# A change to a kernel

A Trainium2 kernel in raw Bass. Each change is traced through the code before it is run; then its result is given, and at the end why.

## The inputs

From the reference program:

~~~python
kernel_name = 'mk_adj_resnorm_d2_adj_r2_01cb90'
~~~

The reference program's inputs, by name, type and shape:

~~~text
x: float32 [128, 128, 128]
adj: float32 [128, 128]
L0_gnn_W1: float32 [256, 128]
L0_gnn_b1: float32 [256]
L0_gnn_g1: float32 [256]
L0_gnn_be1: float32 [256]
L0_gnn_W2: float32 [128, 256]
L0_gnn_b2: float32 [128]
L0_gnn_g2: float32 [128]
L0_gnn_be2: float32 [128]
L1_gnn_Wg0: float32 [128, 128]
L1_gnn_bg0: float32 [128]
L1_gnn_Wg1: float32 [128, 128]
L1_gnn_bg1: float32 [128]
L1_gnn_Wih: float32 [4, 512, 128]
L1_gnn_Whh: float32 [4, 512, 128]
L1_gnn_bih: float32 [4, 512]
L1_gnn_bhh: float32 [4, 512]
~~~

## The kernel

This version passes the check below. Parts that the changes do not touch are left out, as marked.

~~~python
from contextlib import ExitStack
from dataclasses import dataclass
import numpy as np
import concourse.bass as bass
from concourse import mybir
ALU = mybir.AluOpType
ACT = mybir.ActivationFunctionType
AX_X = mybir.AxisListType.X
F32 = mybir.dt.float32
F16 = mybir.dt.float16
P = 128
BANK = 512
CB = BANK // P
GB = 2 * CB
EPS = 1e-5
W_SCALE = 16.0
AGG_SCALE = 16.0
I, F, G, O = range(4)
T_TILE = 16
@dataclass(frozen=True)
class Unit:
    p: int
    tile: int
    s: int
    @property
    def first(self):
        return self.s == 0
    @property
    def last(self):
        return self.s == self.p - 1
    @property
    def kept(self):
        return self.p == 4 and self.last
    @property
    def windows(self):
        return min(CB, P // self.p - CB * self.tile)
    @property
    def cols(self):
        return BANK if self.p == 1 else self.windows * P
    @property
    def gates(self):
        return (G, I, O) if self.first else (G, I, F, O)
    @property
    def blocked(self):
        return self.p == 1 and self.tile >= N_GROUPED
    def times(self):
        t0 = self.p * CB * self.tile + self.s
        return slice(t0, t0 + self.p * (self.windows - 1) + 1, self.p)
def sources(u):
    if u.p == 2:
        return [Unit(1, N_GROUPED + (8 * u.tile + 7) // 32, 0)]
    if u.p == 3:
        return [Unit(2, k, 1) for k in range(12 * u.tile // 8, min(12 * u.tile + 11, 125) // 8 + 1)]
    if u.p == 4:
        return [Unit(2, k, 1) for k in (2 * u.tile, 2 * u.tile + 1)] + [
            Unit(3, k, 2) for k in range(16 * u.tile // 12, min((16 * u.tile + 15) // 12, 10) + 1)]
    return []
N_EARLY, N_GROUPED = 2 * 16, 28
# ... lines 59 to 70 left out
def late_units():
    order = [Unit(*(int(k) for k in word.split("."))) for word in LATE.split()]
    done = {Unit(1, n, 0) for n in range(N_EARLY)}
# ... lines 74 to 82 left out
UNITS = [Unit(1, n, 0) for n in range(N_EARLY)] + late_units()
NUMBER = {u: n for n, u in enumerate(UNITS)}
GATE0 = [sum(len(u.gates) for u in UNITS[:n]) for n in range(len(UNITS) + 1)]
# ... lines 86 to 91 left out
def halves_through(n):
    return HALVES0[n + 1]
def gate_bank(q):
    return q % EARLY_RING if q < GATE0[N_GROUPED] else (q - GATE0[N_GROUPED]) % LATE_RING
def gate_before(q):
    first = GATE0[N_GROUPED]
    if q < first + EARLY_RING:
        return q - EARLY_RING
    return q - LATE_RING if q >= first + LATE_RING else -1
LN_PIECES = [(0, 0, 4), (0, 4, 8)] + [(g, 0, 8) for g in range(1, 16)]
# ... lines 102 to 107 stand in the diff
    def put(table, n, piece):
        table.setdefault(min(n, end), []).append(piece)
# ... lines 110 to 121 stand in the diff
            at = max(at, free)
            while at in fixed:
                at += 1
            places.append((at, (tile, r)))
            free = at + 1
    for at, piece in sorted(places):
        if piece[1] == 3:
            put(turns, at, piece)
        put(stats, at + 1, piece)
        if piece[1] >= 2:
            put(moments, at + 1, (piece[0], 0 if piece[1] == 2 else 3))
    return moves, lands, turns, stats, moments
MOVES, LANDS, TURNS, STATS, MOMENTS = ln_slots()
def in_order(table):
    return [piece for n in sorted(table) for piece in table[n]]
# ... lines 137 to 145 stand in the diff
                       Wg0, bg0, Wg1, bg1, Wih, Whh, bih, bhh, out):
    B = x.shape[0]
    H1 = W1.shape[0] // P
    CHUNKS = B // CB
    GROUPS = B // GB
    GCOLS = GB * P
    PERIODS = Wih.shape[0]
    NG = 4 * PERIODS
    TILES = P // T_TILE
    assert x.shape[1:] == (P, P) and H1 == 2 and B == P and GROUPS == 16 and PERIODS == 4
# ... lines 156 to 158 left out
    with ExitStack() as ctx:
        def sb(name, shape, dt=F32):
            return ctx.enter_context(nc.sbuf_tensor(name, shape, dt))
        def sem(name):
            return ctx.enter_context(nc.semaphore(name))
        ident = sb("ident", [P, P])
        ident16 = sb("ident16", [P, P], F16)
        ones = sb("ones", [P, P])
        minus_half = sb("minus_half", [P, 16])
# ... lines 168 to 172 left out
        w1T = sb("w1T", [P, 2, H1 * P], F16)
        w2T = sb("w2T", [P, H1, P])
        wg0_sb = sb("wg0_sb", [P, P])
        wg1_sb = sb("wg1_sb", [P, P])
        vec = sb("vec", [P, P])
        gate_bias = sb("gate_bias", [P, NG])
        small = sb("small", [P, 16])
# ... lines 180 to 186 stand in the diff
        st2 = sb("st2", [P, CHUNKS, 6])
        mean_var = sb("mean_var", [P, 3, 2])
        bn_scale = sb("bn_scale", [P, 3])
        bn_shift = sb("bn_shift", [P, 3])
# ... lines 191 to 196 stand in the diff
        aggT = ring[:, 2, :].bitcast(F16).rearrange("p (k s n) -> p k s n", k=2, s=2)
        res = [ring[:, k, :].rearrange("p (b n) -> p b n", b=GB) for k in range(4)]
        h0T, u1 = (ring[:, k, :].rearrange("p (b n) -> p b n", b=GB) for k in (4, 5))
        x1_tile = [half.rearrange("p k (t n) -> p (k t) n", n=P) for half in
                   [ring[:, 2 * k:2 * k + 2, :] for k in range(3)] + [slots[:, 10 + 2 * k:12 + 2 * k, :] for k in range(3)]]
        X1_RING = len(x1_tile)
        def z_slot(g):
            return slots[:, g, :].rearrange("p (b n) -> p b n", b=GB)
        def gnn16(g):
            return slots[:, g, :].bitcast(F16).rearrange("p (s h n) -> p s h n", s=2, h=2)
        last_gnn16 = slots[:, GROUPS - 2:GROUPS, :].bitcast(F16).rearrange("p g (s h n) -> p g s h n", s=2, h=2)
        cell_bufs, hid_bufs = {}, {}
        for n, (p, k) in enumerate((p, k) for p, count in CELLS.items() for k in range(count)):
            cell_bufs[p, k] = slots[:, n // 2, n % 2 * BANK:(n % 2 + 1) * BANK]
            hid_bufs[p, k] = slots[:, 5 + n // 2, n % 2 * BANK:(n % 2 + 1) * BANK].bitcast(F16)\
                .rearrange("p (s n) -> p s n", s=2)
        work = sb("work", [P, 10, BANK])
        acts = work[:, 0:8, :].rearrange("p (k g) n -> p k g n", k=2)
# ... lines 215 to 220 stand in the diff
        w12_rows = blocks[:, 28:32, :]
        vec_rows = blocks[:, 32, :]
        bg1_rows = blocks[:, 33, :]
        assert 2 * NG - 4 <= 28
        VB1, VG1, VBE1, VB2, VG2, VBE2, VIH, VHH, VBG0 = 0, 2, 4, 6, 7, 8, 9, 9 + NG, 9 + 2 * NG
# ... lines 226 to 228 left out
        W_BANK = (6, 7, 0, 1, 0, 1, 2)
# ... lines 230 to 236 left out
        end_mv = sb("end_mv", [P, TILES, 5, 4 * CB])
        ps = ctx.enter_context(nc.psum_tensor("ps", [P, 8, BANK], F32))
        OUT = (2, 3, 4, 5)
        U0, Z, H0, U1, GNN = (3, 4), (5, 6), (7, 3), (4, 5), (6, 7)
        TURN = 6
        N_BLOCKED_GROUP = GROUPS - 2
        ld_adj, ld_w12, ld_wg, ld_vec, ld_bg = (
            sem(f"ld_{n}") for n in ("adj", "w12", "wg", "vec", "bg"))
        ld_lstm = [sem(f"ld_lstm{job}") for job in range(W_JOBS)]
        consts_done, prep_pe, prep_dve, dinv_done = (
            sem(n) for n in ("consts_done", "prep_pe", "prep_dve", "dinv_done"))
        w_turned, w_hi_done, w_lo_done = sem("w_turned"), sem("w_hi_done"), sem("w_lo_done")
        x_loaded = [sem(f"x_loaded{k}") for k in range(4)]
        agg_summed, agg_hi_done, agg_lo_done = sem("agg_summed"), sem("agg_hi_done"), sem("agg_lo_done")
# ... lines 251 to 256 stand in the diff
        x1_spilled = [sem(f"x1_spilled{k}") for k in range(4)]
        z_ready, z_turned, y_ready, y_stats, ln_var, ln_step, ln_rstd, ln_offset, x1_ready = (
            sem(n) for n in ("z_ready", "z_turned", "y_ready", "y_stats", "ln_var", "ln_step", "ln_rstd",
                             "ln_offset", "x1_ready"))
        u0_summed, u0_copied = sem("u0_summed"), sem("u0_copied")
        h0_summed, h0_copied = sem("h0_summed"), sem("h0_copied")
        u1_summed, u1_copied = sem("u1_summed"), sem("u1_copied")
        gnn_summed, gnn_hi_done, gnn_lo_done = sem("gnn_summed"), sem("gnn_hi_done"), sem("gnn_lo_done")
        gate_summed, gate_done, cell_part, cell_done, tanh_done, hid_done, hi_done, lo_done = (
            sem(n) for n in ("gate_summed", "gate_done", "cell_part", "cell_done", "tanh_done", "hid_done",
                             "hi_done", "lo_done"))
        x1_loaded = [sem(f"x1_loaded{k}") for k in range(X1_RING)]
        h_moved = [sem(f"h_moved{s}") for s in range(2)]
        h_added = sem("h_added")
        h_turned, end_added, end_stats_done, end_step, end_var, end_rstd, end_scaled, tail_scaled = (
            sem(n) for n in ("h_turned", "end_added", "end_stats_done", "end_step", "end_var", "end_rstd",
                             "end_scaled", "tail_scaled"))
        out_written = [sem(f"out_written{k}") for k in range(X1_RING)]
# ... lines 275 to 278 left out
        def wait(eng, semaphore, count):
            if not isinstance(count, int) or count > 0:
                eng.wait_ge(semaphore, count)
# ... lines 282 to 316 left out
        def _(sp):
# ... lines 318 to 336 left out
            def load_weights(job):
                rows = Wih[job] if job < PERIODS else Whh[job - PERIODS + 1]
# ... lines 339 to 344 left out
            def load_residual(g):
                sp.dma_start(res[g % 4], x_rows[:, g * GB:(g + 1) * GB, :]).then_inc(res_loaded[g % 4], 16)
            def spill(g):
                sp.wait_ge(x1_ready, pieces_through(g))
                sp.dma_start(x1_rows[:, g * GB:(g + 1) * GB, :], res[g % 4]).then_inc(x1_spilled[g % 4], 16)
            sp.wait_ge(chan_summed, H1 * CHUNKS)
            for g in range(4):
                load_residual(g)
            for g in range(GROUPS):
                spill(g)
                if 2 <= g < GROUPS - 2:
                    sp.wait_ge(x1_spilled[(g - 2) % 4], 16 * ((g - 2) // 4 + 1))
                    sp.wait_ge(u0_summed, 2 * (g - 1))
                    load_residual(g + 2)
            def load_x1(tile):
                sp.dma_start(x1_tile[tile % X1_RING], x1_dram[:, tile * T_TILE:(tile + 1) * T_TILE, :])\
                    .then_inc(x1_loaded[tile % X1_RING], 16)
            for k in range(4):
                sp.wait_ge(x1_spilled[k], 16 * (GROUPS // 4))
            sp.wait_ge(gnn_summed, 2 * GROUPS)
            sp.wait_ge(gate_done, GATE0[N_EARLY])
            for tile in range(X1_RING):
                load_x1(tile)
# ... lines 368 to 386 stand in the diff
                        "b (m r) d -> b m r d", r=4)[:, :, rows, :],
                    x1_tile[tile % X1_RING].rearrange("p (m r) d -> p m r d", r=4)[:, :, rows, :])\
                    .then_inc(out_written[tile % X1_RING], 16)
                if piece[1] == 3 and tile + X1_RING < TILES:
                    sp.wait_ge(out_written[tile % X1_RING], 32 * (tile // X1_RING + 1))
                    load_x1(tile + X1_RING)
            for n in range(N_EARLY, len(UNITS) + OUT_DELAY):
                for tile in MOVES.get(n, ()):
                    move_rows(tile)
                for piece in MOMENTS.get(n - OUT_DELAY, ()):
                    write_rows(piece)
            for k in range(X1_RING):
                sp.wait_ge(out_written[k], 32 * len(range(k, TILES, X1_RING)))
        @block.gpsimd
        def _(pool):
            nc.gpsimd.memset(vec_rows, 0.0).then_inc(consts_done, 1)
            nc.gpsimd.memset(ident[:], 0.0).then_inc(consts_done, 1)
            nc.gpsimd.memset(ident16[:], 0.0).then_inc(consts_done, 1)
            nc.gpsimd.memset(ones[:], 1.0).then_inc(consts_done, 1)
            nc.gpsimd.memset(minus_half[:], -0.5).then_inc(consts_done, 1)
            nc.gpsimd.memset(small[:], 0.0).then_inc(consts_done, 1)
            pool.wait_ge(consts_done, 6)
            for m in (ident, ident16):
                nc.gpsimd.affine_select(out=m[:], in_=m[:], compare_op=ALU.not_equal, fill=1.0, base=0,
                                        pattern=[[-1, P]], channel_multiplier=1).then_inc(consts_done, 1)
            pool.wait_ge(prep_dve, DEG_STEP)
            nc.gpsimd.tensor_tensor(small[:, 4:5], small[:, 3:4], minus_half[:, 0:1], ALU.pow)\
                .then_inc(dinv_done, 1)
# ... lines 415 to 424 stand in the diff
                nc.gpsimd.tensor_tensor(mv[:, 4, b0:b1], mv[:, 3, b0:b1], minus_half[:, 0:b1 - b0], ALU.pow)\
                    .then_inc(ln_rstd, 1)
                pool.wait_ge(ln_step, 4 * (n + 1))
                pool.wait_ge(ln_rstd, n + 1)
                if n < N_SCALARE:
                    nc.gpsimd.tensor_tensor(mv[:, 2, b0:b1], mv[:, 1, b0:b1], mv[:, 4, b0:b1], ALU.mult)\
                        .then_inc(ln_offset, 1)
                    continue
                if n == N_SCALARE:
                    pool.wait_ge(x1_ready, n)
                for b in range(GB):
                    row = res[g % 4][:, b, :]
                    last = nc.gpsimd.tensor_scalar(row, row, mv[:, 1, b:b + 1], mv[:, 4, b:b + 1],
                                                   ALU.subtract, ALU.mult)
                last.then_inc(x1_ready, 1)
            def add_rows(tile):
                n = MOVE_ORDER.index(tile)
                rows = first_rows(x1_tile[tile % X1_RING])
                pool.wait_ge(x1_loaded[tile % X1_RING], 16 * (tile // X1_RING + 1))
# ... lines 444 to 450 stand in the diff
                cols = slice(rows.start * CB, rows.stop * CB)
                mv = end_mv[:, tile, :, :]
# ... lines 453 to 459 stand in the diff
                for r in rows:
                    for m in range(CB):
                        row = x1_tile[tile % X1_RING][:, 4 * m + r, :]
                        k = r * CB + m
                        last = nc.gpsimd.tensor_scalar(row, row, mv[:, 1, k:k + 1], mv[:, 4, k:k + 1],
                                                       ALU.subtract, ALU.mult)
                last.then_inc(end_scaled, 1)
            for n in range(N_EARLY, len(UNITS)):
                for tile in LANDS.get(n, ()):
# ... lines 469 to 472 left out
        def _(pe):
            def keep_busy(bank, times):
                for _ in range(times):
                    nc.tensor.matmul(ps[:, bank, 0:P], ones[:], ones[:], start=True, stop=True)
# ... lines 477 to 480 left out
            nc.tensor.transpose(ps[:, 0, 0:P], adj_n[:], ident[:]).then_inc(prep_pe, 1)
            keep_busy(3, 2)
            pe.wait_ge(ld_w12, 32)
            for j in range(4):
                last = nc.tensor.transpose(ps[:, 7, j * P:(j + 1) * P], w12_rows[:, j, :], ident[:])
            last.then_inc(prep_pe, 1)
            keep_busy(3, 3)
            pe.wait_ge(prep_dve, SCALED_STEP)
            nc.tensor.transpose(ps[:, 4, 0:P], tmp_pp[:], ident[:]).then_inc(prep_pe, 1)
            def aggregate(c):
                pe.wait_ge(x_loaded[c % 4], 16 * (c // 4 + 1))
                wait(pe, agg_lo_done, c - 1)
                for b in range(CB):
# ... lines 494 to 512 stand in the diff
                    last = nc.tensor.transpose(ps[:, W_BANK[job], j * P:(j + 1) * P],
                                               lstm_rows[:, job * 4 + j, :], ident[:])
                last.then_inc(w_turned, 1)
            keep_busy(3, 1)
# ... lines 517 to 519 left out
            nc.tensor.transpose(ps[:, 6, 0:P], vec_rows, ident[:]).then_inc(prep_pe, 1)
            nc.tensor.matmul(ps[:, 5, 0:P], ones[:], adjT[:], start=True, stop=True).then_inc(prep_pe, 1)
            pe.wait_ge(prep_dve, W1T_STEP)
            for c in range(CHUNKS):
                if c == 1:
                    pe.wait_ge(prep_dve, RS_STEP)
                if c + 1 < CHUNKS:
# ... lines 527 to 531 left out
                    nc.tensor.matmul(ps[:, 6, 0:P], minus_c[:, 0, :], wg1_sb[:], start=True, stop=True)\
                        .then_inc(prep_pe, 1)
            pe.wait_ge(prep_dve, PREP_STEPS)
            pe.wait_ge(agg_lo_done, CHUNKS)
# ... lines 536 to 551 stand in the diff
                turn_weights(job)
            keep_busy(H0[0], 12)
            def lstm_unit(n):
                u = UNITS[n]
                before = None if u.first else Unit(u.p, u.tile, u.s - 1)
                x_hi, x_lo = unit_input(u, 0), unit_input(u, 1)
                if before:
                    h_hi, h_lo = unit_output(before, 0), unit_output(before, 1)
# ... lines 560 to 562 left out
                def acc(j):
                    return gate_columns(ps[:, gate_bank(GATE0[n] + j), :], u)
                def high_inputs(j):
                    wait(pe, gate_done, gate_before(GATE0[n] + j) + 1)
# ... lines 567 to 573 left out
                def low_inputs(j):
                    last = nc.tensor.matmul(acc(j), weights(wih, j)[0], x_lo, start=False, stop=u.first)
# ... lines 576 to 607 left out
            def blocked_group(n, g):
# ... lines 609 to 613 left out
                hi, lo = (unit_input(u, part)[:, g, :, :] for part in range(2))
# ... lines 615 to 620 left out
                for j in range(len(u.gates)):
                    last = nc.tensor.matmul(gate(j), weights(j, 0), lo, start=False, stop=True)
                    if g == 1:
                        last.then_inc(gate_summed, 1)
            def turn_z(g, busy=(0, 0)):
                for h in range(2):
# ... lines 627 to 632 left out
                    for b in range(CB):
                        last = nc.tensor.transpose(ps[:, Z[h], b * P:(b + 1) * P], z_slot(g)[:, h * CB + b, :],
# ... lines 635 to 637 left out
            def mix_u0(g):
                for h in range(2):
                    pe.wait_ge(x1_ready, 1 + h if g == 0 else pieces_through(g))
                    wait(pe, h0_copied if h == 0 else u1_copied, 2 * g if h == 0 else 2 * g - 1)
                    for b in range(CB):
                        last = nc.tensor.matmul(ps[:, U0[h], b * P:(b + 1) * P], res[g % 4][:, h * CB + b, :],
# ... lines 644 to 647 left out
            def layer_h0(g):
                for h in range(2):
                    pe.wait_ge(u0_copied, 2 * g + h + 1)
                    if h == 0:
                        wait(pe, gnn_lo_done, 2 * g)
                    nc.tensor.matmul(ps[:, H0[h], :], wg0_sb[:], z_slot(g)[:, h * CB:(h + 1) * CB, :].rearrange(
                        "p b n -> p (b n)"), start=True, stop=True).then_inc(h0_summed, 1)
            def layer_u1(g):
                for h in range(2):
                    pe.wait_ge(h0_copied, 2 * g + h + 1)
                    if h == 1:
                        wait(pe, y_ready, 2 * min(g + 2, GROUPS - 1) + 1)
                    for b in range(CB):
                        last = nc.tensor.matmul(ps[:, U1[h], b * P:(b + 1) * P], h0T[:, h * CB + b, :],
                                                wg1_sb[:], start=True, stop=True)
                    last.then_inc(u1_summed, 1)
            def mix_gnn(g):
                for h in range(2):
                    pe.wait_ge(u1_copied, 2 * g + h + 1)
                    if h == 0:
                        wait(pe, y_ready, 2 * min(g + 2, GROUPS - 1) + 2)
                    by_time = ps[:, GNN[h], :].rearrange("p (n b) -> p n b", b=CB)
                    for b in range(CB):
                        last = nc.tensor.matmul(by_time[:, :, b], u1[:, h * CB + b, :], adjT[:],
                                                start=True, stop=True)
                    last.then_inc(gnn_summed, 1)
            def turn_h(tile):
                n = TURN_ORDER.index((tile, 3))
                last = NUMBER[Unit(4, tile, 3)]
                pe.wait_ge(hid_done, last + 1)
                wait(pe, end_added, n - 1)
                for m in range(CB):
                    done = nc.tensor.transpose(ps[:, TURN + n % 2, m * P:(m + 1) * P],
                                               acts[:, last % 2, O, m * P:(m + 1) * P], ident[:])
                done.then_inc(h_turned, 1)
            pe.wait_ge(out_stored, CHUNKS)
            turn_z(0, busy=(0, 2))
            turn_z(1, busy=(6, 6))
            for g in range(GROUPS):
                mix_u0(g)
# ... lines 688 to 701 left out
            for n in (N_GROUPED, N_GROUPED + 1):
                blocked_group(n, 1)
            for n in range(N_GROUPED + 2, N_EARLY):
                lstm_unit(n)
            for n in range(N_EARLY, len(UNITS)):
                lstm_unit(n)
                for tile, _ in TURNS.get(n, ()):
                    turn_h(tile)
        @block.scalar
        def _(act):
            act.wait_ge(consts_done, 6)
            nc.scalar.activation(act_warm[:], ones[:, 0:1], ACT.Sigmoid)
            def agg_hi(c):
                act.wait_ge(agg_summed, c + 1)
                wait(act, chan_summed, H1 * (c - 1))
                nc.scalar.activation(aggT[:, c % 2, 0, :], ps[:, c % 2, :], ACT.Copy).then_inc(agg_hi_done, 1)
            def store_channels(c):
                for h in range(H1):
                    act.wait_ge(chan_summed, H1 * c + h + 1)
                    nc.scalar.activation(store[:, h, c * BANK:(c + 1) * BANK], ps[:, 2 + 2 * (c % 2) + h, :],
                                         ACT.Identity, bias=vec[:, VB1 + h:VB1 + h + 1],
                                         scale=1.0 / (AGG_SCALE * W_SCALE))\
                        .then_inc(chan_stored, 1)
            def weights_hi(job):
                act.wait_ge(w_turned, job + 1)
                nc.scalar.activation(split_weights(job)[:, 0, :], ps[:, W_BANK[job], :], ACT.Copy,
                                     scale=W_SCALE).then_inc(w_hi_done, 1)
            agg_hi(0)
            act.wait_ge(prep_dve, VEC_STEP)
            for c in range(CHUNKS):
                if c + 1 < CHUNKS:
                    agg_hi(c + 1)
# ... lines 734 to 749 stand in the diff
            def gates(n, js=range(4)):
                u = UNITS[n]
                for j, gate in enumerate(u.gates):
                    if j not in js:
                        continue
                    q = GATE0[n] + j
                    act.wait_ge(gate_summed, q + 1)
                    if j == 0 and n >= 2:
                        before = UNITS[n - 2]
                        if before.kept:
                            act.wait_ge(h_turned, TURN_ORDER.index((before.tile, 3)) + 1)
                        else:
                            act.wait_ge(lo_done, halves_through(n - 2))
                    row = 4 * (u.p - 1) + gate
                    nc.scalar.activation(acts[:, n % 2, gate, 0:u.cols], ps[:, gate_bank(q), 0:u.cols],
                                         ACT.Tanh if gate == G else ACT.Sigmoid,
                                         bias=gate_bias[:, row:row + 1], scale=1.0 / W_SCALE)\
# ... lines 767 to 771 left out
            def affine_z(g, cols=slice(0, GCOLS)):
                z = slots[:, g, cols]
                nc.scalar.activation(z, z, ACT.Identity, bias=bn_shift[:, H1:H1 + 1],
                                     scale=bn_scale[:, H1:H1 + 1]).then_inc(z_ready, 1)
            def x1_scale(n):
                g, b0, b1 = LN_PIECES[n]
                act.wait_ge(ln_offset, n + 1)
                for b in range(b0, b1):
                    row = res[g % 4][:, b, :]
                    last = nc.scalar.activation(row, row, ACT.Identity, bias=ln_mv[:, g % 2, 2, b:b + 1],
                                                scale=ln_mv[:, g % 2, 4, b:b + 1])
# ... lines 783 to 825 left out
        def _(dve):
# ... lines 827 to 857 left out
            def agg_lo(c):
                dve.wait_ge(agg_hi_done, c + 1)
                nc.vector.tensor_tensor(aggT[:, c % 2, 1, :], ps[:, c % 2, :], aggT[:, c % 2, 0, :], ALU.subtract)\
                    .then_inc(agg_lo_done, 1)
# ... lines 862 to 870 left out
            for b in range(CB):
                step(nc.vector.tensor_scalar(minus_c[:, b, :], row_sums[:], vec[:, VBG0:VBG0 + 1], -1.0,
                                             ALU.mult, ALU.mult))
            assert steps[0] == MINUS_C_STEP
            step(nc.vector.tensor_tensor(gate_bias[:], vec[:, VIH:VIH + NG], vec[:, VHH:VHH + NG], ALU.add))
            def u1_biases():
                dve.wait_ge(ld_bg, 16)
                dve.wait_ge(prep_pe, 6)
# ... lines 879 to 888 stand in the diff
                nc.vector.scalar_tensor_tensor(parts[:, 1, :], ps[:, W_BANK[job], :], W_SCALE, parts[:, 0, :],
                                               ALU.mult, ALU.subtract).then_inc(w_lo_done, 1)
# ... lines 891 to 902 stand in the diff
                dve.wait_ge(bn_step, 2 * k + 1)
                nc.vector.tensor_tensor(bn_shift[:, cols], mean_var[:, k, 0:1], bn_scale[:, cols], ALU.mult)\
                    .then_inc(bn_step, 1)
# ... lines 906 to 917 stand in the diff
            def store_out(c):
                nc.vector.tensor_scalar(store[:, 0, c * BANK:(c + 1) * BANK], ps[:, OUT[c % 4], :],
# ... lines 920 to 927 stand in the diff
                    weights_lo(W_LO_AT.index(c))
            dve.wait_ge(bn_moments, H1 + 1)
            nc.vector.tensor_tensor(mean_var[:, H1, 0:1], mean_var[:, H1, 0:1], vec[:, VB2:VB2 + 1], ALU.add)\
                .then_inc(out_mean, 1)
            dve.wait_ge(out_mean, 1)
            batch_norm(H1, VG2, VBE2)
            for job in range(W_FIRST, W_JOBS - 1):
                weights_lo(job)
            def cell(n):
                u = UNITS[n]
                i, f, gg = (acts[:, n % 2, gate, 0:u.cols] for gate in (I, F, G))
                dve.wait_ge(gate_done, GATE0[n] + 2)
                if u.first:
                    nc.vector.tensor_tensor(unit_cell(n), i, gg, ALU.mult).then_inc(cell_done, 1)
                    return
                c = unit_cell(n)
                nc.vector.tensor_tensor(gg, i, gg, ALU.mult).then_inc(cell_part, 1)
                dve.wait_ge(gate_done, GATE0[n] + 3)
                nc.vector.tensor_tensor(c, f, c, ALU.mult).then_inc(cell_part, 1)
                dve.wait_ge(cell_part, 2 * PART0[n] + 2)
                nc.vector.tensor_tensor(c, gg, c, ALU.add).then_inc(cell_done, 1)
# ... lines 949 to 968 left out
            def moments(stats, mv, steps, steps_before, var_done, sign=1.0):
                (even, even_m2), (odd, odd_m2) = ((stats[:, :, k], stats[:, :, k + 1]) for k in (1, 4))
                diff, mean, m2, var = (mv[:, k, :] for k in range(4))
# ... lines 972 to 976 left out
                nc.vector.scalar_tensor_tensor(var, diff, 0.25, diff, ALU.mult, ALU.mult).then_inc(steps, 1)
                dve.wait_ge(steps, steps_before + 4)
                nc.vector.scalar_tensor_tensor(var, m2, 1.0 / P, var, ALU.mult, ALU.add).then_inc(var_done, 1)
            def x1_moments(n):
                g, b0, b1 = LN_PIECES[n]
                dve.wait_ge(y_ready, 2 * g + b1 // CB)
                for b in range(b0, b1):
                    nc.vector.bn_stats(ln_stats[:, b, :], res[g % 4][:, b, :]).then_inc(y_stats, 1)
# ... lines 985 to 989 left out
            def relu_h0(g, h):
                dve.wait_ge(h0_summed, 2 * g + h + 1)
                nc.vector.tensor_tensor(h0T[:, h * CB:(h + 1) * CB, :].rearrange("p b n -> p (b n)"), ps[:, H0[h], :],
                                        turned[:, 0:BANK], ALU.max).then_inc(h0_copied, 1)
            def bias_u1(g, h):
                dve.wait_ge(u1_summed, 2 * g + h + 1)
                nc.vector.tensor_tensor(u1[:, h * CB:(h + 1) * CB, :].rearrange("p b n -> p (b n)"), ps[:, U1[h], :],
                                        turned[:, BANK:2 * BANK], ALU.add).then_inc(u1_copied, 1)
            def gnn_lo(g):
                for h in range(2):
                    dve.wait_ge(gnn_hi_done, 2 * g + h + 1)
                    nc.vector.scalar_tensor_tensor(gnn16(g)[:, 1, h, :], ps[:, GNN[h], :], 0.0,
                                                   gnn16(g)[:, 0, h, :], ALU.max, ALU.subtract)\
                        .then_inc(gnn_lo_done, 1)
            def end_add(tile):
                n = TURN_ORDER.index((tile, 3))
                rows = x1_tile[tile % X1_RING].rearrange("p (m r) d -> p r m d", r=4)[:, 3, :, :]
                dve.wait_ge(h_turned, n + 1)
                dve.wait_ge(x1_loaded[tile % X1_RING], 16 * (tile // X1_RING + 1))
                nc.vector.tensor_tensor(rows, ps[:, TURN + n % 2, :].rearrange("p (m d) -> p m d", m=CB), rows,
                                        ALU.add).then_inc(end_added, 1)
            def end_row_stats(tile, r):
                rows = x1_tile[tile % X1_RING].rearrange("p (m r) d -> p r m d", r=4)[:, r, :, :]
                if r == 3:
                    dve.wait_ge(end_added, TURN_ORDER.index((tile, r)) + 1)
                else:
                    dve.wait_ge(h_added, 32 * (MOVE_ORDER.index(tile) + 1))
                for m in range(CB):
                    nc.vector.bn_stats(end_stats[:, tile % 2, r, m, :], rows[:, m, :]).then_inc(end_stats_done, 1)
            def end_moments(piece):
                n = MOMENT_ORDER.index(piece)
                tile, rows = piece[0], moment_rows(piece)
                dve.wait_ge(end_stats_done, CB * (STAT_ORDER.index((tile, rows.stop - 1)) + 1))
# ... lines 1023 to 1040 stand in the diff
            x1_moments(1)
            residual(1, 0)
            residual(1, 1)
            x1_moments(2)
# ... lines 1045 to 1070 left out
            end = len(UNITS) - 1
            for n in range(N_GROUPED, len(UNITS)):
                delayed = n > N_GROUPED and not needs_before(n)
                if n > N_GROUPED and not delayed:
                    hidden_lo(n - 1)
                cell(n)
                if delayed and not UNITS[n - 1].kept:
                    hidden_lo(n - 1)
                if n < end:
                    for tile, r in STATS.get(n, ()):
                        if r == 3:
                            end_add(tile)
# ... lines 1083 to 1088 stand in the diff
                hidden(n)
                if not UNITS[n].kept:
                    hidden_hi(n)
            for tile, r in STATS[end]:
                if (tile, r) == STATS[end][-1]:
                    end_add(tile)
                end_row_stats(tile, r)
# ... lines 1096 to 1103 stand in the diff
W1T_STEP = 13
VEC_STEP = 14
RS_STEP = 17
MINUS_C_STEP = 21
# ... lines 1108 to 1112 left out
def kernel(**inputs):
# ... lines 1114 to 1119 left out
    for name in _INS:
        a = _np.ascontiguousarray(inputs[name])
        arrays[f"in_{name}_dram"] = a
        args.append(nc.dram_tensor(f"in_{name}_dram", a.shape, _mybir.dt.from_np(a.dtype), kind="ExternalInput").ap())
    for i, (shape, dtype) in enumerate(_OUTS):
        dt = _mybir.dt.from_np(_np.dtype(dtype))
        args.append(nc.dram_tensor(f"out_{i}_dram", shape, dt, kind="ExternalOutput").ap())
# ... lines 1127 to 1130 left out
~~~

## The check

Each version is built for the chip and then run in the instruction-level simulator with its race detector on. The run must end, and the outputs must be finite and agree with the reference within bounds. A version can fail by a data race, a semaphore race, a deadlock, NaN or inf, wrong values, a read of memory that it has not written, or a refusal by the build. The simulator fills memory that was never written with NaN and refuses most reads of bytes that still belong to an earlier tile.

## Change 1, to the kernel above

~~~diff
--- before.py
+++ after.py
@@ -102,6 +102,9 @@
 N_SCALARE = 3
 def pieces_through(g):
     return g + 2
+ROW_BUFFERS = (0, 0, 0, 0, 0, 1, 0, 1)
+ROWS_ADDED = 6
+LAST_OF_FIRST_ROWS = max(n for n, u in enumerate(UNITS) if u.p > 1 and u.times().start < 12)
 def ln_slots():
     moves, lands, turns, stats, moments = {}, {}, {}, {}, {}
     end = len(UNITS) - 1
@@ -110,12 +113,15 @@
     fixed = {}
     for tile in range(P // T_TILE):
         fixed[NUMBER[Unit(4, tile, 3)] + 1] = tile
-    wanted = []
+    wanted, added, start = [], {}, 0
     for tile in range(P // T_TILE):
         written = max(NUMBER[v] for v in sources(Unit(4, tile, 0)))
-        put(moves, written + 1, tile)
-        put(lands, written + 3, tile)
-        wanted.append((max(written + 7, NUMBER[Unit(4, tile, 0)]), tile))
+        start = max(written + 1, start + 3, added.get(ROW_BUFFERS[tile], 0),
+                    LAST_OF_FIRST_ROWS + 2 if ROW_BUFFERS[tile] == 1 else 0)
+        added[ROW_BUFFERS[tile]] = start + ROWS_ADDED
+        put(moves, start, tile)
+        put(lands, start + 2, tile)
+        wanted.append((start + ROWS_ADDED, tile))
     places, free = [(at, (tile, 3)) for at, tile in fixed.items()], 0
     for at, tile in sorted(wanted):
         for r in range(3):
@@ -137,9 +143,10 @@
 MOVE_ORDER, TURN_ORDER, STAT_ORDER, MOMENT_ORDER = (in_order(t) for t in (MOVES, TURNS, STATS, MOMENTS))
 assert MOVE_ORDER == in_order(LANDS)
 OUT_DELAY = 4
+BY_VECTOR = [(6, 0)] + MOMENTS[len(UNITS) - 1]
+POOLED = [piece for piece in MOMENT_ORDER if piece not in BY_VECTOR]
+SCALES = {max(n for n in STATS if (6, 2) in STATS[n]) + 2 + r: (6, r) for r in range(3)}
 TAIL = MOMENTS[len(UNITS) - 1]
-N_TAIL = len(TAIL)
-N_POOLED = len(MOMENT_ORDER) - N_TAIL
 def moment_rows(piece):
     return range(0, 3) if piece[1] == 0 else range(3, 4)
 def resnorm_gnn_kernel(nc, x, adj, W1, b1, g1, be1, W2, b2, g2, be2,
@@ -180,7 +187,6 @@
         row_sums = sb("row_sums", [P, P])
         turned = sb("turned", [P, 3 * BANK])
         minus_c, u1_bias = (turned[:, k * BANK:(k + 1) * BANK].rearrange("p (b n) -> p b n", b=CB) for k in range(2))
-        h_rows = turned[:].bitcast(F16).rearrange("p (s k d) -> p s k d", s=2, d=P)
         wih = sb("wih", [P, 2, NG * P], F16)
         whh = sb("whh", [P, 2, (NG - 4) * P], F16)
         st1 = sb("st1", [P, H1, CHUNKS, 6])
@@ -191,6 +197,7 @@
         bn_rstd = sb("bn_rstd", [P, 3])
         store = sb("store", [P, H1, B * P])
         hist = store[:, 1, :].bitcast(F16).rearrange("p (s t b) -> p s t b", s=2, b=B)
+        h_rows = turned[:].bitcast(F16).rearrange("p (s k d) -> p s k d", s=2, d=P), hist[:, :, 0:12, :]
         slots = store[:, 0, :].rearrange("p (k n) -> p k n", n=GCOLS)
         ring = sb("ring", [P, 6, GCOLS])
         x_in = ring[:, 0:2, :].rearrange("p k (j n) -> p (k j) n", n=BANK)
@@ -215,6 +222,9 @@
         relu1 = [ring[:, k, :].rearrange("p (h n) -> p h n", h=H1) for k in (4, 5)] + \
             [work[:, k:k + H1, :] for k in (0, H1)]
         RELUS = 4
+        LEAD = 3
+        RELU_ORDER = [(c, 0) for c in range(LEAD)] + [(c, 1) for c in range(LEAD)] + \
+            [(c, h) for c in range(LEAD, CHUNKS) for h in range(H1)]
         tanh_c = work[:, 8:10, :]
         blocks = work[:, :, :].rearrange("p k (j n) -> p (k j) n", n=P)
         lstm_rows = blocks[:, 0:2 * NG - 4, :]
@@ -251,6 +261,7 @@
         chan_summed, chan_stored, chan_stats = sem("chan_summed"), sem("chan_stored"), sem("chan_stats")
         bn_moments, bn_rstd_done, bn_step, bn_ready, out_mean = (
             sem("bn_moments"), sem("bn_rstd_done"), sem("bn_step"), sem("bn_ready"), sem("out_mean"))
+        eps_added = sem("eps_added")
         relu_done, out_summed, out_stored, out_stats = (
             sem("relu_done"), sem("out_summed"), sem("out_stored"), sem("out_stats"))
         res_loaded = [sem(f"res_loaded{k}") for k in range(4)]
@@ -368,19 +379,23 @@
             def move_rows(tile):
                 n = MOVE_ORDER.index(tile)
                 sp.wait_ge(lo_done, halves_through(max(NUMBER[v] for v in sources(Unit(4, tile, 0)))))
-                wait(sp, h_added, 32 * n)
+                before = [k for k in range(n) if ROW_BUFFERS[MOVE_ORDER[k]] == ROW_BUFFERS[tile]]
+                if before:
+                    sp.wait_ge(h_added, 32 * (before[-1] + 1))
+                elif ROW_BUFFERS[tile] == 1:
+                    sp.wait_ge(h_added, 32)
+                    sp.wait_ge(gate_summed, GATE0[LAST_OF_FIRST_ROWS + 1])
                 for s in range(2):
                     for m in range(CB):
                         t = tile * T_TILE + 4 * m
-                        sp.dma_start(h_rows[:, s, 3 * m:3 * m + 3, :],
+                        sp.dma_start(h_rows[ROW_BUFFERS[tile]][:, s, 3 * m:3 * m + 3, :],
                                      hist[:, s, t:t + 3, :].rearrange("p t b -> p (t b)"),
                                      transpose=True).then_inc(h_moved[s], 16)
             def write_rows(piece):
-                n = MOMENT_ORDER.index(piece)
-                if n < N_POOLED:
-                    sp.wait_ge(end_scaled, n + 1)
+                if piece in BY_VECTOR:
+                    sp.wait_ge(tail_scaled, BY_VECTOR.index(piece) + 1)
                 else:
-                    sp.wait_ge(tail_scaled, n - N_POOLED + 1)
+                    sp.wait_ge(end_scaled, POOLED.index(piece) + 1)
                 tile, rows = piece[0], slice(moment_rows(piece).start, moment_rows(piece).stop)
                 sp.dma_start(
                     out[:, tile * T_TILE:(tile + 1) * T_TILE, :].rearrange(
@@ -415,10 +430,7 @@
             for k in range(H1 + 1):
                 rstd = bn_rstd[:, k:k + 1]
                 pool.wait_ge(bn_moments, k + 1)
-                nc.gpsimd.tensor_scalar(rstd, mean_var[:, k, 1:2], EPS, 1.0, ALU.add, ALU.mult)\
-                    .then_inc(bn_rstd_done, 1)
-                pool.wait_ge(bn_rstd_done, 2 * k + 1)
-                nc.gpsimd.tensor_tensor(rstd, rstd, minus_half[:, 0:1], ALU.pow).then_inc(bn_rstd_done, 1)
+                nc.gpsimd.tensor_tensor(rstd, mean_var[:, k, 1:2], minus_half[:, 0:1], ALU.pow).then_inc(bn_rstd_done, 1)
             for n, (g, b0, b1) in enumerate(LN_PIECES):
                 mv = ln_mv[:, g % 2, :, :]
                 pool.wait_ge(ln_var, n + 1)
@@ -444,7 +456,7 @@
                 for s in range(2):
                     pool.wait_ge(h_moved[s], 16 * CB * (n + 1))
                     wait(pool, h_added, 16 * (2 * n + s))
-                    nc.gpsimd.dma_start(rows, h_rows[:, s, :, :].rearrange("p (m r) d -> p m (r d)", r=3), accum_op=ALU.add).then_inc(h_added, 16)
+                    nc.gpsimd.dma_start(rows, h_rows[ROW_BUFFERS[tile]][:, s, :, :].rearrange("p (m r) d -> p m (r d)", r=3), accum_op=ALU.add).then_inc(h_added, 16)
             def scale_rows(piece):
                 n = MOMENT_ORDER.index(piece)
                 tile, rows = piece[0], moment_rows(piece)
@@ -453,7 +465,7 @@
                 pool.wait_ge(end_var, n + 1)
                 nc.gpsimd.tensor_tensor(mv[:, 4, cols], mv[:, 3, cols], minus_half[:, 0:CB * len(rows)], ALU.pow)\
                     .then_inc(end_rstd, 1)
-                if n >= N_POOLED:
+                if piece in BY_VECTOR:
                     return
                 pool.wait_ge(end_step, 4 * (n + 1))
                 pool.wait_ge(end_rstd, n + 1)
@@ -494,19 +506,24 @@
                     last = nc.tensor.matmul(ps[:, c % 2, b * P:(b + 1) * P], x_in[:, c % 4, b * P:(b + 1) * P],
                                             ahatT[:], start=True, stop=True)
                 last.then_inc(agg_summed, 1)
+            def low(c, h):
+                pe.wait_ge(agg_lo_done, c + 1)
+                nc.tensor.matmul(ps[:, 2 + 2 * (c % 2) + h, :], w1T[:, 0, h * P:(h + 1) * P], aggT[:, c % 2, 1, :],
+                                 start=False, stop=True).then_inc(chan_summed, 1)
             def channels(c):
                 pe.wait_ge(agg_hi_done, c + 1)
                 wait(pe, chan_stored, H1 * (c - 1))
                 acc = [ps[:, 2 + 2 * (c % 2) + h, :] for h in range(H1)]
-                hi, lo = aggT[:, c % 2, 0, :], aggT[:, c % 2, 1, :]
+                hi = aggT[:, c % 2, 0, :]
                 for h in range(H1):
                     cols = slice(h * P, (h + 1) * P)
                     nc.tensor.matmul(acc[h], w1T[:, 0, cols], hi, start=True, stop=False)
                     nc.tensor.matmul(acc[h], w1T[:, 1, cols], hi, start=False, stop=False)
-                pe.wait_ge(agg_lo_done, c + 1)
-                for h in range(H1):
-                    nc.tensor.matmul(acc[h], w1T[:, 0, h * P:(h + 1) * P], lo, start=False, stop=True)\
-                        .then_inc(chan_summed, 1)
+                    if c == CHUNKS - 1:
+                        low(c, h)
+                if c < CHUNKS - 1:
+                    for h in range(H1):
+                        low(c, h)
             def turn_weights(job):
                 pe.wait_ge(ld_lstm[job], 16)
                 for j in range(4):
@@ -536,16 +553,17 @@
             for job in range(W_FIRST):
                 turn_weights(job)
             pe.wait_ge(chan_stored, H1 * (CHUNKS - 1))
-            keep_busy(OUT[0], 15)
-            def second_layer(c):
-                wait(pe, out_stored, c + 1 - len(OUT))
-                for h in range(H1):
-                    pe.wait_ge(relu_done, H1 * c + h + 1)
-                    last = nc.tensor.matmul(ps[:, OUT[c % 4], :], w2T[:, h, :], relu1[c % RELUS][:, h, :],
-                                            start=(h == 0), stop=(h == H1 - 1))
-                last.then_inc(out_summed, 1)
-            for c in range(CHUNKS):
-                second_layer(c)
+            keep_busy(OUT[0], 11)
+            def second_layer(c, h):
+                if h == 0:
+                    wait(pe, out_stored, c + 1 - len(OUT))
+                pe.wait_ge(relu_done, RELU_ORDER.index((c, h)) + 1)
+                last = nc.tensor.matmul(ps[:, OUT[c % 4], :], w2T[:, h, :], relu1[c % RELUS][:, h, :],
+                                        start=(h == 0), stop=(h == H1 - 1))
+                if h == H1 - 1:
+                    last.then_inc(out_summed, 1)
+            for c, h in RELU_ORDER:
+                second_layer(c, h)
             pe.wait_ge(w_lo_done, W_FIRST)
             pe.wait_ge(out_stored, CHUNKS - 3)
             for job in range(W_FIRST, W_JOBS):
@@ -734,16 +752,16 @@
                 store_channels(c)
             for job in range(W_FIRST):
                 weights_hi(job)
-            def relu_chunk(c):
-                wait(act, out_summed, c + 1 - RELUS)
-                for h in range(H1):
-                    if c == 0:
-                        act.wait_ge(bn_ready, h + 1)
-                    nc.scalar.activation(relu1[c % RELUS][:, h, :], store[:, h, c * BANK:(c + 1) * BANK], ACT.Relu,
-                                         bias=bn_shift[:, h:h + 1], scale=bn_scale[:, h:h + 1])\
-                        .then_inc(relu_done, 1)
-            for c in range(CHUNKS):
-                relu_chunk(c)
+            def relu_half(c, h):
+                if h == 0:
+                    wait(act, out_summed, c + 1 - RELUS)
+                if c == 0:
+                    act.wait_ge(bn_ready, h + 1)
+                nc.scalar.activation(relu1[c % RELUS][:, h, :], store[:, h, c * BANK:(c + 1) * BANK], ACT.Relu,
+                                     bias=bn_shift[:, h:h + 1], scale=bn_scale[:, h:h + 1])\
+                    .then_inc(relu_done, 1)
+            for c, h in RELU_ORDER:
+                relu_half(c, h)
             for job in range(W_FIRST, W_JOBS):
                 weights_hi(job)
             act.wait_ge(bn_ready, H1 + 1)
@@ -879,10 +897,11 @@
                 for b in range(CB):
                     step(nc.vector.tensor_tensor(u1_bias[:, b, :], bg1_rows, ps[:, 6, 0:P], ALU.subtract))
                 assert steps[0] == PREP_STEPS
-            def channel_stats(c):
-                for h in range(H1):
-                    dve.wait_ge(chan_stored, H1 * c + h + 1)
-                    nc.vector.bn_stats(st1[:, h, c, :], store[:, h, c * BANK:(c + 1) * BANK]).then_inc(chan_stats, 1)
+            def channel_stats(c, h):
+                dve.wait_ge(chan_stored, H1 * c + h + 1)
+                nc.vector.bn_stats(st1[:, h, c, :], store[:, h, c * BANK:(c + 1) * BANK]).then_inc(chan_stats, 1)
+            def add_eps(m2):
+                nc.vector.tensor_scalar(m2, m2, EPS * B * P, None, ALU.add).then_inc(eps_added, 1)
             def weights_lo(job):
                 dve.wait_ge(w_hi_done, job + 1)
                 parts = split_weights(job)
@@ -891,12 +910,17 @@
             for c in range(CHUNKS):
                 if c + 1 < CHUNKS:
                     agg_lo(c + 1)
-                channel_stats(c)
+                channel_stats(c, 0)
+                if c < CHUNKS - 1:
+                    channel_stats(c, 1)
+                if c == 0:
+                    dve.wait_ge(chan_stats, H1)
+                    add_eps(st1[:, :, 0, 2])
                 if c == U1_BIAS_AT:
                     u1_biases()
             def batch_norm(k, gamma, beta):
                 cols = slice(k, k + 1)
-                dve.wait_ge(bn_rstd_done, 2 * (k + 1))
+                dve.wait_ge(bn_rstd_done, k + 1)
                 dve.wait_ge(bn_moments, k + 1)
                 nc.vector.tensor_tensor(bn_scale[:, cols], vec[:, gamma:gamma + 1], bn_rstd[:, cols], ALU.mult)\
                     .then_inc(bn_step, 1)
@@ -906,12 +930,16 @@
                 dve.wait_ge(bn_step, 2 * k + 2)
                 nc.vector.tensor_tensor(bn_shift[:, cols], vec[:, beta:beta + 1], bn_shift[:, cols],
                                         ALU.subtract).then_inc(bn_ready, 1)
-            dve.wait_ge(chan_stats, H1 * CHUNKS)
-            for h in range(H1):
+            dve.wait_ge(eps_added, 1)
+            def channel_moments(h):
+                dve.wait_ge(chan_stats, H1 * CHUNKS - 1 + h)
                 nc.vector.bn_aggr(mean_var[:, h, :], st1[:, h, :, :].rearrange("p c s -> p (c s)"))\
                     .then_inc(bn_moments, 1)
-            for h in range(H1):
-                batch_norm(h, VG1 + h, VBE1 + h)
+            channel_moments(0)
+            channel_stats(CHUNKS - 1, 1)
+            batch_norm(0, VG1, VBE1)
+            channel_moments(1)
+            batch_norm(1, VG1 + 1, VBE1 + 1)
             def out_statistics(c):
                 dve.wait_ge(out_summed, c + 1)
                 nc.vector.bn_stats(st2[:, c, :], ps[:, OUT[c % 4], :]).then_inc(out_stats, 1)
@@ -920,8 +948,12 @@
                                         vec[:, VB2:VB2 + 1], None, ALU.add).then_inc(out_stored, 1)
             for c in range(CHUNKS):
                 out_statistics(c)
+                if c == 1:
+                    dve.wait_ge(out_stats, 1)
+                    add_eps(st2[:, 0, 2:3])
                 if c == CHUNKS - 1:
                     dve.wait_ge(out_stats, CHUNKS)
+                    dve.wait_ge(eps_added, 2)
                     nc.vector.bn_aggr(mean_var[:, H1, :], st2[:].rearrange("p c s -> p (c s)")).then_inc(bn_moments, 1)
                 store_out(c)
                 if c in W_LO_AT:
@@ -1023,18 +1055,18 @@
                 cols = slice(rows.start * CB, rows.stop * CB)
                 moments(end_stats[:, tile % 2, :, :, :].rearrange("p r m s -> p (r m) s")[:, cols, :],
                         end_mv[:, tile, :, cols], end_step, 4 * n, end_var)
-            def end_scale(piece):
+            def end_scale(tile, r):
+                piece = (tile, 3 if r == 3 else 0)
                 n = MOMENT_ORDER.index(piece)
-                tile = piece[0]
                 dve.wait_ge(end_step, 4 * (n + 1))
                 dve.wait_ge(end_rstd, n + 1)
-                for r in moment_rows(piece):
-                    for m in range(CB):
-                        row = x1_tile[tile % X1_RING][:, 4 * m + r, :]
-                        k = r * CB + m
-                        last = nc.vector.tensor_scalar(row, row, end_mv[:, tile, 1, k:k + 1],
-                                                       end_mv[:, tile, 4, k:k + 1], ALU.subtract, ALU.mult)
-                last.then_inc(tail_scaled, 1)
+                for m in range(CB):
+                    row = x1_tile[tile % X1_RING][:, 4 * m + r, :]
+                    k = r * CB + m
+                    last = nc.vector.tensor_scalar(row, row, end_mv[:, tile, 1, k:k + 1],
+                                                   end_mv[:, tile, 4, k:k + 1], ALU.subtract, ALU.mult)
+                if r == moment_rows(piece).stop - 1:
+                    last.then_inc(tail_scaled, 1)
             residual(0, 0)
             x1_moments(0)
             residual(0, 1)
@@ -1083,6 +1115,8 @@
                         end_row_stats(tile, r)
                     for piece in MOMENTS.get(n, ()):
                         end_moments(piece)
+                    if n in SCALES:
+                        end_scale(*SCALES[n])
                 else:
                     for tile, _ in STATS[end][:-1]:
                         end_add(tile)
@@ -1096,8 +1130,8 @@
                 for piece in MOMENTS[end]:
                     if (tile, r) == (piece[0], moment_rows(piece).stop - 1):
                         end_moments(piece)
-            for piece in TAIL:
-                end_scale(piece)
+            for tile, r in TAIL:
+                end_scale(tile, r)
 DEG_STEP = 9
 SCALED_STEP = 10
 AHAT_STEP = 11
~~~

### Trace

1. Hunks in order.
- Constants: ROW_BUFFERS, ROWS_ADDED, LAST_OF_FIRST_ROWS. ln_slots: new `start` per tile, which sets the slots of moves, lands and wanted stats.
- BY_VECTOR, POOLED and SCALES replace N_TAIL and N_POOLED.
- h_rows becomes a pair: `turned`, and `hist[:, :, 0:12, :]`.
- LEAD and RELU_ORDER; new semaphore eps_added.
- move_rows: the h_added wait changes, with a gate_summed wait for the second buffer. write_rows: tail_scaled or end_scaled by piece.
- Pool: one pow per batch norm; add_rows reads the chosen buffer; scale_rows returns for BY_VECTOR.
- PE: `low(c, h)`; second_layer split by half; 11 busy matmuls in place of 15.
- Scalar: relu_half.
- Vector: channel_stats per half, add_eps, channel_moments, eps on st2, end_scale per row.

2. Does add_eps give var + EPS? `add_eps(st1[:, :, 0, 2])` adds EPS·B·P = 0.16384 to one M2 field per channel. `moments` takes fields 2 and 5 as sums of squares and divides by P, so the field is count times variance. The count is 32 chunks × 512 = 16384 = B·P, so the aggregate gains exactly EPS. The read-modify-write follows `dve.wait_ge(chan_stats, H1)`, and the aggregation follows `dve.wait_ge(eps_added, 1)`. For st2, chunk 0 is awaited by out_stats ≥ 1 and the aggregate by eps_added ≥ 2.

3. Half order of the moments. The loop leaves chan_stats at 63 after (31,0), and `H1 * CHUNKS - 1 + h` is 63 for h = 0 and 64 for h = 1. channel_stats(31,1) is issued between them. bn_moments rises 1, 2, 3; Pool increments bn_rstd_done once per k, and batch_norm waits k+1. In-place hazard on mean_var[:, 2]: Pool reads column 1 while Vector rewrites column 0, so the bytes are disjoint.

4. Channel matmuls of c = 31. They use banks 4 and 5: hi, hi, low for h = 0, then the same for h = 1. Each accumulation group has its own bank, so one group's start cannot clear the other's bits. agg_lo_done ≥ 32 precedes the low one. chan_summed becomes 63, then 64, as store_channels expects.

5. RELU_ORDER is (0,0),(1,0),(2,0),(0,1),(1,1),(2,1),(3,0),(3,1),(4,0)... Could second_layer(2,0) overwrite bank 4 before Scalar has stored chunk 31? It waits for relu_done ≥ 3; the relus wait for bn_ready ≥ 1. Vector passed chan_stored ≥ 64 in channel_stats(31,1) before batch_norm(0), so the bank has been read. (0,1) waits bn_ready 2, and later h = 1 halves follow it on Scalar. The open groups sit in banks 2, 3 and 4. For c = 4, Scalar waits out_summed ≥ 1 and PE waits out_stored ≥ 1; chunk 0 completes at the fourth entry without chunk 4. No cycle, and the four relu buffers suffice.

6. The tail scaling. BY_VECTOR starts with (6,0). The Vector engine scales (6,0), (6,1), (6,2) in three slots and increments at r = 2, then handles TAIL. A TAIL piece with row 0 would never increment, but the code for STATS[end] calls end_add on all its entries, which only fits r = 3. LATE is left out, so whether the new slots keep to this, and whether all SCALES keys lie below end, cannot be computed. The counts agree otherwise: SP waits 1 for (6,0), then 2 onward; Pool's end_scaled follows POOLED in issue order.

7. The second row buffer: who still uses hist times 0 to 11? Writers are the p = 1 units, p = 2 tiles 0 and 1 and p = 3 tile 0, those of p = 2 and p = 3 all in sources(Unit(4,0,0)), and all are covered by SP's lo_done wait for tile 0. Readers among the gate matmuls have start < 12, and `sp.wait_ge(gate_summed, GATE0[LAST_OF_FIRST_ROWS + 1])` covers the last. Tile 0's move reads t 0 to 14; `sp.wait_ge(h_added, 32)` covers it, since start grows strictly and MOVE_ORDER is 0..7. The bytes are free.

8. Reuse of buffers. Tile 6: before = [0..4], wait 160, so tile 4's two adds are done. Tile 7: before = [5], wait 192, tiles 0 to 5 added. Neither buffer is overwritten before its adds, provided those adds themselves started on complete rows. That rests on h_moved.

9. h_moved. Each tile gives 4 transposes per s, each +16, so 64 on h_moved[s]. Pool waits `16 * CB * (n + 1)`: 64 for tile 0, 320 for tile 4, 384 for tile 5, 448 for tile 6. Formerly SP waited `h_added, 32 * n` before tile n, so every move of tile n-1 had landed before a further increment could be posted. Now:
- tile 5 waits h_added ≥ 32 only, with tile 4 possibly in flight;
- tile 6 waits 160, which says nothing of tile 5's moves;
- tile 7 waits 192, which says nothing of tile 6's.
By these waits alone, while tile 5's last transpose is unfinished, tile 6's transposes can add to the same h_moved[s] and lift it to 384. The Trainium skill's DMA page states that completion on an issuing engine is not FIFO, and that two DMAs in flight must not share one semaphore where an intermediate count is awaited. That is this wait.

10. Does another path order tile 5's moves before tile 6's? SP's lo_done wait reaches Vector, whose end_row_stats waits h_added for a tile, but those stats are placed at start + 6 + 1 or later. SP's write_rows for a piece comes four slots after its moments. Spacing between starts can be 3 slots, and the lo_done wait names a unit at most start - 1. So with spacing under about seven slots nothing orders them. LATE is left out and the actual spacing is unseen; but a second buffer for tiles 5 and 7, with a spacing rule of 3 against ROWS_ADDED = 6, is only of use where neighbours come closer than 6. A wide spacing would close it through Vector's order.

11. Transposes all issue from SP, one stream, so the crossbar corruption warning does not apply. Pool's accumulating DMAs remain serial by `wait(pool, h_added, 16 * (2 * n + s))`. The new destination is a 2-byte SBUF slice of the same shape as before, and alignment holds at multiples of 256 bytes.

12. Weighing. Arithmetic, PSUM banks, relu order and hist reuse close. The one open fault is the shared h_moved[s]: Pool's waits of 320, 384 or 448 can be met by the next tile's increments where the two starts lie close. The resulting early read of the rows would follow from it, so the semaphore race is met first. The remaining doubt is the unseen slot spacing. The forecast is a semaphore race on h_moved.

Verdict before the run: it fails with a semaphore race (chance of passing: 40 in 100).

### Result

The version failed with a semaphore race.

~~~text
SemaphoreRace: SP (I-280) increments semaphore 179:h_moved0 from 320 to 336 and is not ordered after Pool (I-642)'s wait for it >= 320, which can be met by SP (I-267) (incremented it to 272), SP (I-268) (incremented it to 288), SP (I-269) (incremented it to 304), SP (I-270) (incremented it to 320) and also by SP (I-268) (incremented it to 288), SP (I-269) (incremented it to 304), SP (I-270) (incremented it to 320) and this update: on hardware the wait may pass after either.
~~~

## Trying a fix

Step 9 found this. Pool I-642's wait for 320 belongs to tile 4, whose moves are SP I-267 to I-270; I-280 is tile 5's first increment, to 336, issued behind only `h_added` 32. Each row buffer needs its own `h_moved` pair, since only moves within one buffer remain serialized.

~~~diff
--- before.py
+++ after.py
@@ -278,5 +278,5 @@
                              "hi_done", "lo_done"))
         x1_loaded = [sem(f"x1_loaded{k}") for k in range(X1_RING)]
-        h_moved = [sem(f"h_moved{s}") for s in range(2)]
+        h_moved = [sem(f"h_moved{k}") for k in range(4)]
         h_added = sem("h_added")
         h_turned, end_added, end_stats_done, end_step, end_var, end_rstd, end_scaled, tail_scaled = (
@@ -391,5 +391,5 @@
                         sp.dma_start(h_rows[ROW_BUFFERS[tile]][:, s, 3 * m:3 * m + 3, :],
                                      hist[:, s, t:t + 3, :].rearrange("p t b -> p (t b)"),
-                                     transpose=True).then_inc(h_moved[s], 16)
+                                     transpose=True).then_inc(h_moved[2 * ROW_BUFFERS[tile] + s], 16)
             def write_rows(piece):
                 if piece in BY_VECTOR:
@@ -455,5 +455,6 @@
                 pool.wait_ge(x1_loaded[tile % X1_RING], 16 * (tile // X1_RING + 1))
                 for s in range(2):
-                    pool.wait_ge(h_moved[s], 16 * CB * (n + 1))
+                    moved = sum(ROW_BUFFERS[k] == ROW_BUFFERS[tile] for k in MOVE_ORDER[:n + 1])
+                    pool.wait_ge(h_moved[2 * ROW_BUFFERS[tile] + s], 16 * CB * moved)
                     wait(pool, h_added, 16 * (2 * n + s))
                     nc.gpsimd.dma_start(rows, h_rows[ROW_BUFFERS[tile]][:, s, :, :].rearrange("p (m r) d -> p m (r d)", r=3), accum_op=ALU.add).then_inc(h_added, 16)
~~~

Buffer 0's counts reach 384 at tile 6 and buffer 1's reach 64 and 128. A buffer's next moves wait on `h_added` for its previous tile, whose adds follow Pool's waits, so later increments are ordered. The two extra semaphores probably fit, the message numbering `h_moved0` 179 against 256. The remaining risk is a fault hidden behind this one, in the unseen tail slots or the reuse of `hist`. Chance of passing: 76 in 100.

The patched version passed the check.

The pass bears out the cure: each buffer's counts wait on its own pair, and both buffers and their overlap stay. It was not run on a chip. Four statements in the try need correction. I-267 to I-270 are tile 4's four moves of half 0, the ones that count on `h_moved0`; its half 1 moves count on `h_moved1`. I-280 is not "behind only `h_added` 32", since SP also waits on `lo_done` and `gate_summed`, and passed `h_added` 128 before tile 4's moves; none of these waits covers tile 4's moves or Pool's wait for them. Nor do "only moves within one buffer remain serialized": tile 7's wait of 192 covers tile 4 as well. A pair for each buffer is one cure and not a need: it would also do to order the next tile's increments after Pool's wait, or after the increments which that wait counts, at the price of the overlap of the two tiles' moves on that semaphore. The forecast's "probably fit" is settled by the build.

## Why change 1 failed

The rule comes from the message and from the Trainium skill's DMA page: completion is not FIFO per issuing engine, and two in-flight DMAs sharing a semaphore can fill each other's count. Before the change, `wait(sp, h_added, 32 * n)` kept a tile's first increment behind both of Pool's `h_moved` waits for the previous tile. The change drops that wait where neighbouring tiles use different buffers, and for tiles 4 and 5 no other wait gives the order, so a chip could let Pool add rows of a tile not yet landed (not run).

The trace in hindsight. The forecast of a semaphore race on `h_moved` was right. Step 9 decided it: "tile 5 waits h_added ≥ 32 only, with tile 4 possibly in flight". The word "only" in it is false, because SP had also passed `h_added` 128 for tile 4 and waits on `lo_done` and `gate_summed`, but the race does not turn on it. Its worked case was tile 6 against tile 5 at 384, while the message reports the pair at 320, which step 12 lists too. Recounted, 64 per tile and half, and SP's waits of 160 and 192 for tiles 6 and 7 hold. Step 10 rested on the left-out LATE; the result settles its doubt for tiles 4 and 5. Step 6's doubt about TAIL and SCALES was left open by this failure. The patched version keeps both as the change wrote them and passes, so they hold for the schedule that is checked.

To carry over. When a second buffer lets a DMA batch start before the previous batch is consumed, check whether both batches still count on one semaphore. Sharing it is safe where the next batch's increments are ordered after the consumer's wait, or after the increments which that wait counts. The relaxed reuse wait may have been the only thing keeping the next increments behind the consumer's wait.
